# Hyena long-convolution layer followed by a weighted mix of linear adapters

A Trainium2 kernel in raw Bass, and a series of changes to it. Each change is traced through the code, then its result is given.

The kernel works in phases that hand data on through DRAM scratch tensors: `prep` builds the filter's first transform stage in `spec1[B]` and mixes the adapter weights, `front` normalizes and projects `x` and transforms it into `spec1`, `middle` multiplies spectra into `spec3`, and `back` inverts the transform, gates, projects and applies the adapter. Each phase has one instruction queue per engine, and after `prep` `pipelined` interleaves that queue's stages, each running its own lag of tiles behind the step counter. In `middle`, a group is 128 rows of `spec1` for eight batches plus the filter: TensorE writes `psZ`, VectorE forms `m1`, ScalarE swaps the two 64-partition halves into `zs`, GpSimd forms `m2`, and `product` adds them for the inverse matmul. Buffers are explicit slots chosen by tile parity or a similar modulus. Within a phase, semaphores order the engines, through cumulative counts computed from the tile number.

## The inputs

The reference program's inputs, by name, type and shape:

~~~text
L0_attn_x: float32 [8, 2048, 512]
L0_attn_in_proj_w: float32 [512, 1536]
L0_attn_in_proj_b: float32 [1536]
L0_attn_short_w: float32 [512, 1, 3]
L0_attn_short_b: float32 [512]
L0_attn_fw1: float32 [1, 64]
L0_attn_fb1: float32 [64]
L0_attn_fw2: float32 [64, 128]
L0_attn_fb2: float32 [128]
L0_attn_fw3: float32 [128, 1024]
L0_attn_fb3: float32 [1024]
L0_attn_out_w: float32 [512, 512]
L0_attn_out_b: float32 [512]
L0_ffn_W: float32 [32, 512, 512]
L0_ffn_b: float32 [32, 512]
L0_ffn_ids: int32 [8]
L0_ffn_weights: float32 [8]
~~~

## The kernel

This version passes the check below. Parts that the changes do not touch are left out, as marked.

~~~python
from contextlib import ExitStack
import numpy as np
import concourse.bass as bass
from concourse import mybir
F32 = mybir.dt.float32
F32R = mybir.dt.float32r
I32 = mybir.dt.int32
ALU = mybir.AluOpType
ACT = mybir.ActivationFunctionType
P = 128
B = 8
L = 2048
C = 512
CT = C // P
N1H = P
N2 = L // N1H
N = 2 * L
SLOTS = P
ROWS = 2 * SLOTS
KG = 4
GROUPS = SLOTS // KG
GB = B + 1
NIDS = 8
NADAPT = 32
EPS = 1e-5
SUB = 4
def stage_matrices():
# ... lines 28 to 80 left out
    same_sp, cross_sp = same(fsp), cross(fsp)
    same_sp[:, :, 1, 0] = fsp[:, :, 1, 0]
    cross_sp[:, :, :, 0] = 0.0
    def tile(first, rest):
        out = np.zeros((2, KG, N2, 2, KG, N2))
        for g in range(KG):
            out[:, g, :, :, g, :] = first if g == 0 else rest
        return out.reshape(P, P)
    kinds = [(fwd, fsp), (same(fwd), same_sp), (cross(fwd), cross_sp), (inv, isp)]
    mid = np.stack([tile(sp, g) for g, sp in kinds] + [tile(g, g) for g, sp in kinds], axis=1)
    return {
        "pos": np.linspace(0.0, 1.0, L).astype(np.float32).reshape(1, L),
        "s1": in_groups(s1.reshape(N1H, N2, ROWS), 2).astype(np.float32),
        "s1x": in_groups(s1x.reshape(1, ROWS), 1).astype(np.float32),
        "s4": in_groups(s4.reshape(ROWS, N2, N1H), 0).astype(np.float32),
        "mid": mid.astype(np.float32),
        "ident": np.eye(P, dtype=np.float32),
    }
def in_groups(a, axis):
    shape = a.shape
    a = a.reshape(shape[:axis] + (GROUPS, KG, 2) + shape[axis + 1:])
    return np.ascontiguousarray(a.swapaxes(axis + 1, axis + 2)).reshape(shape)
def pipelined(eng, outer, tiles, stages):
    fill = max(lag for _, lag in stages)
    def step(i, s, last):
        for stage, lag in stages:
            t = s - lag
            if t >= tiles and not last:
                stage(i + 1, t - tiles)
            elif 0 <= t < tiles:
                stage(i, t)
    for s in range(fill):
        step(0, s, False)
    def one_pass(i, last):
        for s in range(fill, tiles + fill):
            step(i, s, last)
    one_pass(0, False)
    with eng.Fori(1, outer - 1) as i:
        one_pass(i, False)
    one_pass(outer - 1, True)
def old(b, t, n):
    return not (isinstance(b, int) and b * N2 + t < n)
def hyena_adapter_kernel(nc, x, in_w, in_b, short_w, short_b, fw1, fb1, fw2, fb2, fw3, fb3,
                         out_w, out_b, w_ad, b_ad, ids, weights, consts, out):
    ctx = ExitStack()
    spec1 = nc.dram_tensor("spec1", [GB, ROWS * N2, C], F32, kind="Internal").ap()
    spec3 = nc.dram_tensor("spec3", [B, ROWS * N2, C], F32, kind="Internal").ap()
    gate_t = nc.dram_tensor("gate_t", [B, N2, P, C], F32, kind="Internal").ap()
    first_v = nc.dram_tensor("first_v", [B, C], F32, kind="Internal").ap()
    edge_f = nc.dram_tensor("edge_f", [2, P, N2 * C], F32, kind="Internal").ap()
    ad_wt = nc.dram_tensor("ad_wt", [P, CT * C], F32, kind="Internal").ap()
    ad_bias = nc.dram_tensor("ad_bias", [P, C], F32, kind="Internal").ap()
    def sem(name):
        return ctx.enter_context(nc.semaphore(name))
# ... lines 135 to 138 left out
    def prep():
        with ExitStack() as st:
            def sb(name, shape, dt=F32):
                return st.enter_context(nc.sbuf_tensor(name, shape, dt))
            def ps(name):
                return st.enter_context(nc.psum_tensor(name, [P, C], F32))
            LP = L + 2
# ... lines 146 to 161 left out
            H = sb("H", [P, N2 + 2, C])
# ... lines 163 to 208 left out
            LOADS = 15 * 16
            @block.sync
            def _(sp):
                sp.dma_start(pos[:], consts["pos"].partition_broadcast(64)).then_inc(loaded, 16)
                sp.dma_start(w1c[:], fw1.rearrange("a (p b) -> p (a b)", b=1)).then_inc(loaded, 16)
                sp.dma_start(b1c[:], fb1.rearrange("(p b) -> p b", b=1)).then_inc(loaded, 16)
                sp.dma_start(w2s[:], fw2).then_inc(loaded, 16)
                sp.dma_start(b2c[:], fb2.rearrange("(p b) -> p b", b=1)).then_inc(loaded, 16)
                sp.dma_start(w3[:], fw3).then_inc(loaded, 16)
                sp.dma_start(b3r[:], fb3.rearrange("(a n) -> a n", a=1)).then_inc(loaded, 16)
                with nc.allow_non_contiguous_dma(reason="512 words of bias, once"):
                    sp.dma_start(b3c[:], fb3.rearrange("(c p two) -> p c two", p=P, two=2)[:, :, 1]).then_inc(loaded, 16)
                    sp.dma_start(tapc[:], short_w.rearrange("(c p) a w -> p c (a w)", p=P)).then_inc(loaded, 16)
                    sp.dma_start(sbc[:], short_b.rearrange("(c p) -> p c", p=P)).then_inc(loaded, 16)
                sp.dma_start(tapr[:], short_w.rearrange("(o c) a w -> o (c a w)", o=1).partition_broadcast(P)).then_inc(loaded, 16)
                sp.dma_start(wgt[:], weights.rearrange("(a n) -> a n", a=1).partition_broadcast(P)).then_inc(loaded, 16)
                sp.dma_start(ident[:], consts["ident"]).then_inc(loaded, 16)
                sp.dma_start(s1[:], consts["s1"]).then_inc(loaded, 16)
                sp.dma_start(s1x[:], consts["s1x"]).then_inc(loaded, 16)
                sp.dma_start(idst[:], ids.rearrange("(a n) -> a n", a=1)).then_inc(ids_in, 16)
                sp.wait_ge(ids_in, 16)
                for k in range(NIDS):
                    which = sp.value_load(idst[0:1, k:k + 1], min_val=0, max_val=NADAPT - 1)
                    if k >= 1:
                        sp.wait_ge(w_used, 2 * k)
                    sp.dma_start(wload[:], w_ad[bass.ds(which, 1)].rearrange("a (t p) d -> (a p) t d", p=P)).then_inc(w_in, 16)
                    sp.dma_start(bload[:], b_ad[bass.ds(which, 1)].partition_broadcast(P)).then_inc(w_in, 16)
                for n2 in range(N2):
                    sp.wait_ge(s1_out, 2 * n2 + 2)
                    for j in range(2):
                        sp.dma_start(spec1[B].rearrange("(j p n) c -> n p j c", j=2, n=N2)[n2][:, j, :],
                                     s1o[:, j, :]).then_inc(s1_stored, 16)
                sp.wait_ge(s1_stored, 2 * 16 * N2)
                sp.wait_ge(wt_done, CT)
                sp.dma_start(ad_wt, wt[:].rearrange("p t c -> p (t c)")).then_inc(ad_stored, 16)
                sp.wait_ge(w_used, 2 * NIDS)
                sp.dma_start(ad_bias, bsum[:]).then_inc(ad_stored, 16)
                sp.wait_ge(ad_stored, 32)
            @block.gpsimd
            def _(pool):
                pool.memset(ones[:], 1.0).then_inc(zeroed, 1)
                pool.memset(inside[:], 1.0).then_inc(zeroed, 1)
                pool.wait_ge(zeroed, 2)
                pool.memset(inside[:, 0:1], 0.0).then_inc(zeroed, 1)
                pool.memset(inside[:, LP - 1:LP], 0.0).then_inc(zeroed, 1)
                pool.memset(h2[:, 0:1], 0.0).then_inc(zeroed, 1)
                pool.memset(h2[:, LP - 1:LP], 0.0).then_inc(zeroed, 1)
                pool.memset(ht[:, L:L + 1], 0.0).then_inc(zeroed, 1)
                for ct in range(CT):
                    pool.wait_ge(edge_done, 2 * ct + 2)
                    for q, buf in ((0, edge), (1, edge2)):
                        pool.dma_start(edge_f[q].rearrange("p (n c r) -> c p n r", n=N2, c=CT)[ct], buf[:]).then_inc(edge_stored, 16)
                    pool.wait_ge(edge_stored, 32 * (ct + 1))
            @block.scalar
            def _(act):
                act.wait_ge(loaded, LOADS)
                act.activation(h1[:], pos[:], ACT.Gelu, bias=b1c[:], scale=w1c[:]).then_inc(h1_done, 1)
                for q in range(L // C):
                    act.wait_ge(h2_ps, q + 1)
                    act.activation(h2[:, 1 + q * C:1 + (q + 1) * C], pA[q % 2][:], ACT.Gelu, bias=b2c[:]).then_inc(h2_done, 1)
                for e in range(N2 + 2):
                    act.wait_ge(H_ps, e + 1)
                    act.activation(H[:, e, :], pA[e % 2][:], ACT.Copy).then_inc(H_done, 1)
                for ct in range(CT):
                    if ct >= 1:
                        act.wait_ge(edge_done, 2 * ct)
                    for q in range(L // C):
                        act.wait_ge(ht_ps, ct * (L // C) + q + 1)
                        act.activation(ht[:, q * C:(q + 1) * C], pA[q % 2][:], ACT.Identity,
                                       bias=b3c[:, ct:ct + 1]).then_inc(ht_done, 1)
                for n2 in range(N2):
                    for j in range(2):
                        act.wait_ge(s1_ps, 2 * n2 + j + 1)
                        if n2 >= 1:
                            act.wait_ge(s1_stored, 32 * n2)
                        act.activation(s1o[:, j, :], pB[j][:], ACT.Copy).then_inc(s1_out, 1)
# ... lines 285 to 329 left out
            def _(dve):
# ... lines 331 to 349 left out
                for ct in range(CT):
# ... lines 351 to 358 left out
                    dve.tensor_scalar(edge2[:], cum[:].rearrange("p (r n) -> p n r", n=N2), sbc[:, ct:ct + 1], None,
                                      ALU.mult).then_inc(edge_done, 1)
                for k in range(NIDS):
                    dve.wait_ge(w_in, 32 * (k + 1))
                    if k == 0:
                        dve.tensor_scalar(wsum[:], wload[:], wgt[:, 0:1], None, ALU.mult).then_inc(w_used, 1)
                        dve.tensor_scalar(bsum[:], bload[:], wgt[:, 0:1], None, ALU.mult).then_inc(w_used, 1)
                        continue
                    dve.wait_ge(w_used, 2 * k)
                    dve.scalar_tensor_tensor(wsum[:], wload[:], wgt[:, k:k + 1], wsum[:], ALU.mult, ALU.add).then_inc(w_used, 1)
                    dve.scalar_tensor_tensor(bsum[:], bload[:], wgt[:, k:k + 1], bsum[:], ALU.mult, ALU.add).then_inc(w_used, 1)
                for d in range(CT):
                    dve.wait_ge(wt_ps, d + 1)
                    dve.tensor_copy(wt[:, d, :], pA[d % 2][:]).then_inc(wt_done, 1)
    def front():
        with ExitStack() as st:
            def sb(name, shape, dt=F32):
                return st.enter_context(nc.sbuf_tensor(name, shape, dt))
            def ps(name):
                return st.enter_context(nc.psum_tensor(name, [P, C], F32))
# ... lines 379 to 439 left out
            Q = N2 // SUB
            def tile_no(b, t):
                return b * N2 + t
            def group_no(b, t):
                return b * Q + t // SUB
            @block.sync
            def _(sp):
# ... lines 447 to 453 left out
                sp.wait_ge(w_split, 2)
                sp.dma_start(raw[:, 0:N2 * ROWS], consts["s1"].rearrange("p n r -> p (n r)")).then_inc(w_in, 16)
                def load_x(b, t):
                    if t % SUB:
                        return
                    slot = (t // SUB) % 2
                    sp.wait_ge(x_free, group_no(b, t) + 1)
                    sp.dma_start(xg[:, slot], x[b].rearrange("(p n) c -> p n c", n=N2)[:, t:t + SUB, :]).then_inc(x_in[slot], 16)
                def store(b, t):
                    if t == 0:
                        sp.wait_ge(v_done, tile_no(b, 0) + 1)
# ... lines 465 to 469 left out
                    sp.wait_ge(s_out1, tile_no(b, t) + 1)
                    for j in range(2):
                        sp.dma_start(spec1[b].rearrange("(j p n) c -> j p n c", j=2, n=N2)[j, :, t - SUB + 1:t + 1, :],
                                     s1o[:, slot, j]).then_inc(s_stored[slot], 16)
                def store_x2(b, t):
                    if t % SUB != SUB - 1:
                        return
                    slot = (t // SUB) % 2
                    sp.wait_ge(x2_out, tile_no(b, t) + 1)
                    sp.sem_inc(passed_sp, 1)
                    sp.dma_start(gate_t[b].rearrange("n p c -> p n c")[:, t - SUB + 1:t + 1, :],
                                 gto[:, slot].rearrange("p n c r -> p n (c r)")).then_inc(x2_stored[slot], 16)
                pipelined(sp, B, N2, [(load_x, 0), (store, 8), (store_x2, 10)])
                for slot in range(2):
                    sp.wait_ge(s_stored[slot], 16 * 2 * B * Q // 2)
                    sp.wait_ge(x2_stored[slot], 16 * B * Q // 2)
                sp.wait_ge(v0_out, 16 * B)
            @block.scalar
            def _(act):
                wraw = raw[:, 0:CT * 3 * C].rearrange("p (k c w) -> p k c w", k=CT, w=3)
                act.wait_ge(w_in, 16 * CT)
                act.activation(wvh[:], wraw[:, :, :, 0], ACT.Copy).then_inc(hi_split, 1)
                act.activation(wgh[:], wraw[:, :, :, 2], ACT.Copy).then_inc(hi_split, 1)
                act.wait_ge(w_in, 16 * (CT + 1))
                act.activation(s1h[:].rearrange("p n r -> p (n r)"), raw[:, 0:N2 * ROWS], ACT.Copy).then_inc(hi_split, 1)
                act.wait_ge(small_in, 48)
                def norm(b, t):
                    slot = (t // SUB) % 2
                    act.wait_ge(norm_ready, group_no(b, t) + 1)
                    if old(b, t, 2):
                        act.wait_ge(t_ps, tile_no(b, t) - 1)
                    op = act.activation(xn[:, t % 2], xg[:, slot, t % SUB], ACT.Identity,
                                        bias=shift[:, slot, t % SUB:t % SUB + 1],
                                        scale=rstd[:, slot, t % SUB:t % SUB + 1])
                    op.then_inc(xn_done, 1)
                def nt_high(b, t):
                    g = (t // SUB) % 2
                    act.wait_ge(t_ps, tile_no(b, t) + 1)
                    if old(b, t, 2 * SUB):
                        act.wait_ge(x2_ps, (group_no(b, t) - 1) * SUB)
                    act.activation(nth[:, g, :, (t % SUB) * P:(t % SUB + 1) * P],
                                   psT[t % 2][:].rearrange("p (k r) -> p k r", k=CT), ACT.Copy).then_inc(nt_hi, 1)
                def v_high(b, t):
                    act.wait_ge(v_done, tile_no(b, t) + 1)
                    if old(b, t, 2):
                        act.wait_ge(s_ps, 2 * (tile_no(b, t) - 1))
                    act.activation(vh[:, t % 2], v[:, t % 2], ACT.Copy).then_inc(v_hi, 1)
                def s_copy(b, t):
                    slot = (t // SUB) % 2
                    act.wait_ge(s_ps, 2 * tile_no(b, t) + 1)
                    if t % SUB == 0 and old(b, t, 2 * SUB):
                        act.wait_ge(s_stored[slot], 32 * (b * (Q // 2) + t // (2 * SUB)))
                    act.activation(s1o[:, slot, 0, t % SUB], psS[0][:], ACT.Copy).then_inc(s_out0, 1)
                def x2_copy(b, t):
                    slot, ct = (t // SUB) % 2, t % SUB
                    act.wait_ge(x2_ps, tile_no(b, t) + 1)
                    if ct == 0 and old(b, t, 2 * SUB):
                        act.wait_ge(x2_stored[slot], 16 * (b * (Q // 2) + t // (2 * SUB)))
                    act.activation(gto[:, slot, :, ct, :], psX[ct % 2][:].rearrange("p (n r) -> p n r", n=SUB),
                                   ACT.Identity, bias=bgc[:, ct:ct + 1]).then_inc(x2_out, 1)
                pipelined(act, B, N2, [(nt_high, 2), (v_high, 3), (norm, 1), (x2_copy, 6), (s_copy, 4)])
            @block.gpsimd
            def _(pool):
                pool.memset(power[:], -0.5).then_inc(power_set, 1)
                pool.memset(eps[:], EPS).then_inc(power_set, 1)
                pool.memset(minus[:], -1.0).then_inc(power_set, 1)
                pool.wait_ge(w_split, 3)
                pool.wait_ge(power_set, 3)
                def scalars(b, t):
                    if t % SUB:
                        return
                    slot = (t // SUB) % 2
                    n = group_no(b, t)
                    pool.wait_ge(mv_done, (n + 1) * SUB)
                    if old(b, t, 2 * SUB):
                        pool.wait_ge(xn_done, (n - 1) * SUB)
                    pool.tensor_tensor(rstd[:, slot], mv[:, slot, :, 1], eps[:], ALU.add).then_inc(pow_step, 1)
                    pool.tensor_tensor(shift[:, slot], mv[:, slot, :, 0], minus[:], ALU.mult).then_inc(pow_step, 1)
                    pool.wait_ge(pow_step, 3 * n + 2)
                    pool.tensor_tensor(rstd[:, slot], rstd[:, slot], power[:], ALU.pow).then_inc(pow_step, 1)
                    pool.wait_ge(pow_step, 3 * n + 3)
                    pool.tensor_tensor(shift[:, slot], shift[:, slot], rstd[:, slot], ALU.mult).then_inc(norm_ready, 1)
                def v_low(b, t):
                    pool.wait_ge(v_hi, tile_no(b, t) + 1)
                    pool.tensor_tensor(vl[:, t % 2], v[:, t % 2], vh[:, t % 2].bitcast(F32), ALU.subtract).then_inc(v_lo, 1)
                pipelined(pool, B, N2, [(scalars, 0), (v_low, 3)])
            @block.tensor
            def _(pe):
                pe.wait_ge(w_split, 3)
                pe.wait_ge(small_in, 48)
                def turn(b, t):
                    pe.wait_ge(xn_done, tile_no(b, t) + 1)
                    if old(b, t, 2):
                        pe.wait_ge(nt_lo, tile_no(b, t) - 1)
                    for kt in range(CT):
                        mm = pe.transpose(psT[t % 2][:, kt * P:(kt + 1) * P], xn[:, t % 2, kt * P:(kt + 1) * P], ident[:])
                    mm.then_inc(t_ps, 1)
                def project_v(b, t):
# ... lines 568 to 594 left out
            def _(dve):
# ... lines 596 to 605 left out
                def moments(b, t):
# ... lines 607 to 609 left out
                    n = group_no(b, t)
                    dve.wait_ge(x_in[slot], 16 * (b * (Q // 2) + t // (2 * SUB) + 1))
                    for i in range(SUB):
                        dve.bn_stats(stats[:, slot, i], xg[:, slot, i]).then_inc(bn_step, 1)
# ... lines 614 to 627 left out
                def v_bias(b, t):
# ... lines 629 to 631 left out
                    if t == 2:
                        dve.wait_ge(v0_out, 16 * (b + 1))
                    dve.tensor_tensor(v[:, t % 2], psV[t % 2][:], bvr, ALU.add).then_inc(v_done, 1)
                def s_copy(b, t):
                    slot = (t // SUB) % 2
                    dve.wait_ge(s_ps, 2 * tile_no(b, t) + 2)
# ... lines 638 to 641 left out
    def middle():
        with ExitStack() as st:
            def sb(name, shape, dt=F32):
                return st.enter_context(nc.sbuf_tensor(name, shape, dt))
            def ps(name):
                return st.enter_context(nc.psum_tensor(name, [P, C], F32))
            mats = sb("mats", [P, 8, P])
            xin = sb("m_xin", [P, 2, GB, C])
            spec = sb("m_spec", [P, 2, 2, C])
            zs = sb("m_zs", [P, 2, C])
            m1 = sb("m_m1", [P, 2, C])
            m2 = sb("m_m2", [P, 2, C])
            u = sb("m_u", [P, 2, C])
            wo = sb("m_wo", [P, 2, B, C])
            psZ = [ps(f"m_psZ{i}") for i in range(4)]
            psF = [ps("m_psF0"), ps("m_psF1")]
            psW = [ps("m_psW0"), ps("m_psW1")]
            small_in = sem("m_small_in")
            x_in = [sem(f"m_x_in{i}") for i in range(2)]
            f_ps = sem("m_f_ps")
            f_done = sem("m_f_done")
            z_ps = sem("m_z_ps")
            zs_done = sem("m_zs_done")
            m1_done = sem("m_m1_done")
            m2_done = sem("m_m2_done")
            u_done = sem("m_u_done")
            w_ps = sem("m_w_ps")
# ... lines 669 to 671 left out
            T = 2 * GB
            def group(i, t):
                return i * 2 + t // GB
            def data_no(i, t):
                return group(i, t) * B + t % GB - 1
            def kind(m, i, t):
                first = isinstance(i, int) and i == 0 and t < GB
                return mats[:, m if first else m + 4, :]
            def early(i, t, first_groups=2):
                return isinstance(i, int) and i == 0 and t // GB < first_groups
            @block.sync
            def _(sp):
                sp.dma_start(mats[:], consts["mid"]).then_inc(small_in, 16)
                def load(i, t):
                    if t % GB:
                        return
                    par = t // GB
                    if not early(i, t):
                        sp.wait_ge(z_ps, (group(i, t) - 1) * B)
                    sp.dma_start(xin[:, par], spec1.rearrange("b (g p) c -> g p b c", p=P)[group(i, t)]
                                 if isinstance(i, int) else
                                 spec1.rearrange("b (g p) c -> g p b c", p=P)[bass.ds(group(i, t), 1)].rearrange(
                                     "g p b c -> (g p) b c")).then_inc(x_in[par], 16)
                def store(i, t):
                    if t % GB != GB - 1:
                        return
                    par = t // GB
                    sp.wait_ge(w_out, data_no(i, t) + 1)
                    sp.dma_start(spec3.rearrange("b (g p) c -> g p b c", p=P)[group(i, t)]
                                 if isinstance(i, int) else
                                 spec3.rearrange("b (g p) c -> g p b c", p=P)[bass.ds(group(i, t), 1)].rearrange(
                                     "g p b c -> (g p) b c"), wo[:, par]).then_inc(stored[par], 16)
                pipelined(sp, GROUPS // 2, T, [(load, 0), (store, 2)])
                for par in range(2):
                    sp.wait_ge(stored[par], 16 * GROUPS // 2)
            @block.tensor
            def _(pe):
                pe.wait_ge(small_in, 16)
                def stage2(i, t):
                    par = t // GB
                    if t % GB == 0:
                        pe.wait_ge(x_in[par], 16 * (i + 1))
                        if not early(i, t, 1):
                            pe.wait_ge(f_done, 2 * group(i, t))
                        for m in (1, 2):
                            pe.matmul(psF[m - 1][:], kind(m, i, t), xin[:, par, B, :], start=True, stop=True).then_inc(f_ps, 1)
                        return
                    n = data_no(i, t)
                    if not (early(i, t, 1) and t < 5):
                        pe.wait_ge(zs_done, 2 * (n - 3))
                    pe.matmul(psZ[(t % GB - 1) % 4][:], kind(0, i, t), xin[:, par, t % GB - 1, :],
                              start=True, stop=True).then_inc(z_ps, 1)
                def stage3(i, t):
                    if t % GB == 0:
                        return
                    n = data_no(i, t)
                    k = (t % GB - 1) % 2
                    pe.wait_ge(u_done, n + 1)
                    if not (early(i, t, 1) and t < 3):
                        pe.wait_ge(w_out, n - 1)
                    pe.matmul(psW[k][:], kind(3, i, t), u[:, k, :], start=True, stop=True).then_inc(w_ps, 1)
                pipelined(pe, GROUPS // 2, T, [(stage2, 0), (stage3, 3)])
            @block.scalar
            def _(act):
                def spectrum(i, t):
                    if t % GB:
                        return
                    par = t // GB
                    for m in range(2):
                        act.wait_ge(f_ps, 2 * group(i, t) + m + 1)
                        if m == 0 and not early(i, t):
                            act.wait_ge(u_done, (group(i, t) - 1) * B)
                        act.activation(spec[:, par, m, :], psF[m][:], ACT.Copy).then_inc(f_done, 1)
                def swap(i, t):
                    if t % GB == 0:
                        return
                    k = (t % GB - 1) % 2
                    act.wait_ge(m1_done, data_no(i, t) + 1)
                    if not (early(i, t, 1) and t < 3):
                        act.wait_ge(m2_done, data_no(i, t) - 1)
                    for half in range(2):
                        act.activation(zs[(1 - half) * 64:(2 - half) * 64, k, :], psZ[(t % GB - 1) % 4][half * 64:(half + 1) * 64, :],
                                       ACT.Copy).then_inc(zs_done, 1)
                def out_copy(i, t):
                    if t % GB == 0:
                        return
                    par, b = t // GB, t % GB - 1
                    act.wait_ge(w_ps, data_no(i, t) + 1)
                    if b == 0 and not early(i, t):
                        act.wait_ge(stored[par], 16 * i)
                    act.activation(wo[:, par, b, :], psW[b % 2][:], ACT.Copy).then_inc(w_out, 1)
                pipelined(act, GROUPS // 2, T, [(spectrum, 0), (swap, 0), (out_copy, 3)])
            @block.gpsimd
            def _(pool):
                def cross_part(i, t):
                    if t % GB == 0:
                        return
                    par, b = t // GB, t % GB - 1
                    n = data_no(i, t)
                    if b == 0:
                        pool.wait_ge(f_done, 2 * group(i, t) + 2)
                    if not (early(i, t, 1) and b < 2):
                        pool.wait_ge(u_done, n - 1)
                    pool.wait_ge(zs_done, 2 * n + 2)
                    pool.tensor_tensor(m2[:, b % 2, :], zs[:, b % 2, :], spec[:, par, 1, :], ALU.mult).then_inc(m2_done, 1)
                pipelined(pool, GROUPS // 2, T, [(cross_part, 0)])
            @block.vector
            def _(dve):
                def same_part(i, t):
                    if t % GB == 0:
                        return
                    par, b = t // GB, t % GB - 1
                    n = data_no(i, t)
                    dve.wait_ge(z_ps, n + 1)
                    if b == 0:
                        dve.wait_ge(f_done, 2 * group(i, t) + 2)
                    if not (early(i, t, 1) and b < 2):
                        dve.wait_ge(u_done, n - 1)
                    dve.tensor_tensor(m1[:, b % 2, :], psZ[b % 4][:], spec[:, par, 0, :], ALU.mult).then_inc(m1_done, 1)
                def product(i, t):
                    if t % GB == 0:
                        return
                    b = t % GB - 1
                    n = data_no(i, t)
                    dve.wait_ge(m1_done, n + 1)
                    dve.wait_ge(m2_done, n + 1)
                    if not (early(i, t, 1) and b < 2):
                        dve.wait_ge(w_ps, n - 1)
                    dve.tensor_tensor(u[:, b % 2, :], m1[:, b % 2, :], m2[:, b % 2, :], ALU.add).then_inc(u_done, 1)
                pipelined(dve, GROUPS // 2, T, [(same_part, 0), (product, 1)])
    def back():
        with ExitStack() as st:
            def sb(name, shape, dt=F32):
                return st.enter_context(nc.sbuf_tensor(name, shape, dt))
            def ps(name):
                return st.enter_context(nc.psum_tensor(name, [P, C], F32))
# ... lines 808 to 818 left out
            D = 4
# ... lines 820 to 876 left out
            def no(b, t):
                return b * N2 + t
            @block.sync
            def _(sp):
                sp.dma_start(s4[:], consts["s4"].rearrange("(j p) n r -> p j n r", p=P)).then_inc(small_in, 16)
                for q in range(2):
                    sp.dma_start(edge[:, q], edge_f[q].rearrange("p (n c) -> p n c", n=N2)).then_inc(small_in, 16)
                with nc.allow_non_contiguous_dma(reason="4096 words, once"):
                    for ct in range(CT):
                        sp.dma_start(v0[:, ct], first_v.rearrange("b (c p) -> c p b", p=P)[ct]).then_inc(small_in, 16)
                sp.dma_start(bor[:], out_b.rearrange("(a c) -> a c", a=1).partition_broadcast(P)).then_inc(small_in, 16)
                sp.dma_start(bfr[:], ad_bias).then_inc(small_in, 16)
                sp.dma_start(ident[:], consts["ident"]).then_inc(small_in, 16)
                sp.dma_start(raw[:], out_w.rearrange("(k p) c -> p k c", p=P)).then_inc(raw_in, 16)
                sp.wait_ge(lo_split, 1)
                sp.dma_start(raw[:], ad_wt.rearrange("p (k c) -> p k c", k=CT)).then_inc(raw_in, 16)
                def load_conv(b, t):
                    if old(b, t, 2):
                        sp.wait_ge(c_ps, no(b, t) - 1)
                    sp.dma_start(fin[:, t % 2], spec3[b].rearrange("(j p n) c -> n p j c", j=2, n=N2)[t]).then_inc(f_in[t % 2], 16)
                def load_gate(b, t):
                    if old(b, t, 2):
                        sp.wait_ge(o_done, no(b, t) - 1)
                    sp.dma_start(gin[:, t % 2], gate_t[b, t].rearrange("p (c r) -> p c r", c=CT)).then_inc(g_in[t % 2], 16)
                def load_x(b, t):
                    if old(b, t, D):
                        sp.wait_ge(y_done, no(b, t) - D + 1)
                    sp.dma_start(xin[:, t % D], x[b].rearrange("(p n) c -> n p c", n=N2)[t]).then_inc(x_in[t % D], 16)
                pipelined(sp, B, N2, [(load_conv, 0), (load_gate, 0), (load_x, 0)])
            @block.gpsimd
            def _(pool):
                pool.memset(power[:], -0.5).then_inc(power_set, 1)
                pool.memset(eps[:], EPS).then_inc(power_set, 1)
                pool.memset(minus[:], -1.0).then_inc(power_set, 1)
                pool.wait_ge(small_in, 16 * 10)
                pool.wait_ge(power_set, 3)
                def scalars(b, t):
                    pool.wait_ge(mv_done, no(b, t) + 1)
                    if old(b, t, 2):
                        pool.wait_ge(z_done, no(b, t) - 1)
                    r, m = rstd[:, t % 2:t % 2 + 1], shift[:, t % 2:t % 2 + 1]
                    pool.tensor_tensor(r, mv[:, 1:2], eps[:], ALU.add).then_inc(pow_step, 1)
                    pool.tensor_tensor(m, mv[:, 0:1], minus[:], ALU.mult).then_inc(pow_step, 1)
                    pool.wait_ge(pow_step, 3 * no(b, t) + 2)
                    pool.tensor_tensor(r, r, power[:], ALU.pow).then_inc(pow_step, 1)
                    pool.wait_ge(pow_step, 3 * no(b, t) + 3)
                    pool.tensor_tensor(m, m, r, ALU.mult).then_inc(norm_ready, 1)
                def correct(b, t):
                    if old(b, t, 2):
                        pool.wait_ge(o_done, no(b, t) - 1)
                    pool.sem_inc(passed_pool, 1)
                    v0b = v0[:, :, b:b + 1] if isinstance(b, int) else v0[:, :, bass.ds(b, 1)]
                    pool.tensor_tensor(corr[:, t % 2].rearrange("p (c r) -> p c r", c=CT),
                                       edge[:, 0, t].rearrange("p (c r) -> p c r", c=CT),
                                       v0b.to_broadcast([P, CT, P]), ALU.mult).then_inc(corr_step, 1)
                    pool.wait_ge(corr_step, no(b, t) + 1)
                    pool.tensor_tensor(corr[:, t % 2], corr[:, t % 2], edge[:, 1, t], ALU.add).then_inc(corr_done, 1)
                def bias_y(b, t):
                    pool.wait_ge(y_done, no(b, t) + 1)
                    if old(b, t, 2):
                        pool.wait_ge(res_done, no(b, t) - 1)
                    pool.tensor_tensor(yb[:, t % 2], y[:, t % 2], bfr[:], ALU.add).then_inc(yb_done, 1)
                pipelined(pool, B, N2, [(scalars, 2), (bias_y, 2), (correct, 0)])
            @block.scalar
            def _(act):
                act.wait_ge(raw_in, 16)
                act.activation(woh[:], raw[:], ACT.Copy).then_inc(hi_split, 1)
                act.wait_ge(raw_in, 32)
                act.activation(wfh[:], raw[:], ACT.Copy).then_inc(hi_split, 1)
                def o_high(b, t):
                    act.wait_ge(o_done, no(b, t) + 1)
                    if old(b, t, 2):
                        act.wait_ge(o_ps, no(b, t) - 1)
                    act.activation(oh[:, t % 2], o[:], ACT.Copy).then_inc(o_hi, 1)
                def norm(b, t):
                    act.wait_ge(norm_ready, no(b, t) + 1)
                    if old(b, t, 2):
                        act.wait_ge(t_ps, no(b, t) - 1)
                    act.activation(z[:, t % 2], y[:, t % 2], ACT.Identity, bias=shift[:, t % 2:t % 2 + 1],
                                   scale=rstd[:, t % 2:t % 2 + 1]).then_inc(z_done, 1)
                def z_high(b, t):
                    act.wait_ge(t_ps, no(b, t) + 1)
                    if old(b, t, 2):
                        act.wait_ge(ff_ps, no(b, t) - 1)
                    act.activation(zh[:, t % 2], psT[t % 2][:], ACT.Copy).then_inc(z_hi, 1)
                def store(b, t):
                    act.wait_ge(res_done, no(b, t) + 1)
                    act.dma_start(out[b].rearrange("(p n) c -> n p c", n=N2)[t], res[:, t % 2]).then_inc(out_stored[t % 2], 16)
                pipelined(act, B, N2, [(o_high, 1), (norm, 2), (z_high, 3), (store, 5)])
                for i in range(2):
                    act.wait_ge(out_stored[i], 16 * B * N2 // 2)
            @block.tensor
            def _(pe):
                pe.wait_ge(small_in, 16 * 10)
                pe.wait_ge(lo_split, 2)
                def conv(b, t):
                    pe.wait_ge(f_in[t % 2], 16 * (b * (N2 // 2) + t // 2 + 1))
                    if old(b, t, 2):
                        pe.wait_ge(a_done, no(b, t) - 1)
                    for ct in range(CT):
                        for j in range(2):
                            mm = pe.matmul(psC[t % 2][:, ct * P:(ct + 1) * P], fin[:, t % 2, j, ct * P:(ct + 1) * P],
                                           s4[:, j, t, :], start=(j == 0), stop=(j == 1))
                    mm.then_inc(c_ps, 1)
                def project(b, t):
                    pe.wait_ge(o_lo, no(b, t) + 1)
                    if old(b, t, 2):
                        pe.wait_ge(y_done, no(b, t) - 1)
                    for ct in range(CT):
                        mm = mm3(pe, psO[t % 2][:], oh[:, t % 2, ct * P:(ct + 1) * P], ol[:, t % 2, ct * P:(ct + 1) * P],
                                 woh[:, ct], wol[:, ct], ct == 0, ct == CT - 1)
                    mm.then_inc(o_ps, 1)
                def turn(b, t):
                    pe.wait_ge(z_done, no(b, t) + 1)
                    if old(b, t, 2):
                        pe.wait_ge(z_lo, no(b, t) - 1)
                    for ct in range(CT):
                        mm = pe.transpose(psT[t % 2][:, ct * P:(ct + 1) * P], z[:, t % 2, ct * P:(ct + 1) * P], ident[:])
                    mm.then_inc(t_ps, 1)
                def adapt(b, t):
                    pe.wait_ge(z_lo, no(b, t) + 1)
                    if old(b, t, 2):
                        pe.wait_ge(res_done, no(b, t) - 1)
                    for ct in range(CT):
                        mm = mm3(pe, psF[t % 2][:], zh[:, t % 2, ct * P:(ct + 1) * P], zl[:, t % 2, ct * P:(ct + 1) * P],
                                 wfh[:, ct], wfl[:, ct], ct == 0, ct == CT - 1)
                    mm.then_inc(ff_ps, 1)
                pipelined(pe, B, N2, [(conv, 1), (project, 2), (turn, 3), (adapt, 4)])
            @block.vector
            def _(dve):
                for k, (hi, lo) in enumerate(((woh, wol), (wfh, wfl))):
                    dve.wait_ge(hi_split, k + 1)
                    dve.tensor_tensor(lo[:], raw[:], hi[:].bitcast(F32), ALU.subtract).then_inc(lo_split, 1)
                def bias_x(b, t):
                    dve.wait_ge(x_in[t % D], 16 * (b * (N2 // D) + t // D + 1))
                    dve.tensor_tensor(xin[:, t % D], xin[:, t % D], bor[:], ALU.add).then_inc(xb_done, 1)
                def gate(b, t):
                    dve.wait_ge(corr_done, no(b, t) + 1)
                    dve.wait_ge(c_ps, no(b, t) + 1)
                    dve.tensor_tensor(corr[:, t % 2], psC[t % 2][:], corr[:, t % 2], ALU.add).then_inc(a_done, 1)
                    dve.wait_ge(a_done, no(b, t) + 1)
                    dve.wait_ge(g_in[t % 2], 16 * (b * (N2 // 2) + t // 2 + 1))
                    if old(b, t, 1):
                        dve.wait_ge(o_lo, no(b, t))
                    dve.tensor_tensor(o[:], corr[:, t % 2], gin[:, t % 2].rearrange("p c r -> p (c r)"),
                                      ALU.mult).then_inc(o_done, 1)
                def o_low(b, t):
                    dve.wait_ge(o_hi, no(b, t) + 1)
                    dve.tensor_tensor(ol[:, t % 2], o[:], oh[:, t % 2].bitcast(F32), ALU.subtract).then_inc(o_lo, 1)
                def residual(b, t):
                    dve.wait_ge(o_ps, no(b, t) + 1)
                    dve.wait_ge(xb_done, no(b, t) + 1)
                    if old(b, t, 2):
                        dve.wait_ge(yb_done, no(b, t) - 1)
                        dve.wait_ge(z_done, no(b, t) - 1)
                    dve.tensor_tensor(y[:, t % 2], psO[t % 2][:], xin[:, t % D], ALU.add).then_inc(y_done, 1)
                    dve.wait_ge(y_done, no(b, t) + 1)
                    dve.bn_stats(stats[:], y[:, t % 2]).then_inc(bn_step, 1)
# ... lines 1035 to 1042 left out
                def finish(b, t):
                    dve.wait_ge(ff_ps, no(b, t) + 1)
                    dve.wait_ge(yb_done, no(b, t) + 1)
                    if old(b, t, 2):
                        dve.wait_ge(out_stored[t % 2], 16 * (b * (N2 // 2) + t // 2))
                    dve.tensor_tensor(res[:, t % 2], psF[t % 2][:], yb[:, t % 2], ALU.add).then_inc(res_done, 1)
                pipelined(dve, B, N2, [(bias_x, 0), (gate, 1), (o_low, 1), (residual, 2), (z_low, 3), (finish, 4)])
    prep()
# ... lines 1051 to 1053 left out
_INS = ['L0_attn_x', 'L0_attn_in_proj_w', 'L0_attn_in_proj_b', 'L0_attn_short_w', 'L0_attn_short_b', 'L0_attn_fw1',
        'L0_attn_fb1', 'L0_attn_fw2', 'L0_attn_fb2', 'L0_attn_fw3', 'L0_attn_fb3', 'L0_attn_out_w', 'L0_attn_out_b',
        'L0_ffn_W', 'L0_ffn_b', 'L0_ffn_ids', 'L0_ffn_weights']
def kernel(**inputs):
# ... lines 1058 to 1061 left out
    for name in _INS:
        a = np.ascontiguousarray(inputs[name])
        arrays[f"in_{name}_dram"] = a
        args.append(nc.dram_tensor(f"in_{name}_dram", a.shape, mybir.dt.from_np(a.dtype), kind="ExternalInput").ap())
    for name, a in stage_matrices().items():
        a = np.ascontiguousarray(a)
        arrays[f"const_{name}_dram"] = a
        consts[name] = nc.dram_tensor(f"const_{name}_dram", a.shape, mybir.dt.from_np(a.dtype), kind="ExternalInput").ap()
    out = nc.dram_tensor("out_0_dram", (B, L, C), F32, kind="ExternalOutput").ap()
# ... lines 1071 to 1074 left out
~~~

## The check

Each version is built for the chip and then run in the instruction-level simulator with its race detector on. The run must end, and the outputs must be finite and agree with the reference within bounds. A version can fail by a data race (a PSUM bank conflict among them), a semaphore race, a deadlock, NaN or inf, wrong values, a read of memory that it has not written, or a refusal by the build. The simulator fills memory that was never written with NaN and refuses most reads of bytes that still belong to an earlier tile.

## Change 1, to the kernel above

~~~diff
--- before.py
+++ after.py
@@ -653,7 +653,7 @@
             m2 = sb("m_m2", [P, 2, C])
             u = sb("m_u", [P, 2, C])
             wo = sb("m_wo", [P, 2, B, C])
-            psZ = [ps(f"m_psZ{i}") for i in range(4)]
+            psZ = [ps("m_psZ0"), ps("m_psZ1")]
             psF = [ps("m_psF0"), ps("m_psF1")]
             psW = [ps("m_psW0"), ps("m_psW1")]
             small_in = sem("m_small_in")
@@ -717,9 +717,10 @@
                             pe.matmul(psF[m - 1][:], kind(m, i, t), xin[:, par, B, :], start=True, stop=True).then_inc(f_ps, 1)
                         return
                     n = data_no(i, t)
-                    if not (early(i, t, 1) and t < 5):
-                        pe.wait_ge(zs_done, 2 * (n - 3))
-                    pe.matmul(psZ[(t % GB - 1) % 4][:], kind(0, i, t), xin[:, par, t % GB - 1, :],
+                    if not (early(i, t, 1) and t < 3):
+                        pe.wait_ge(m1_done, n - 1)
+                        pe.wait_ge(zs_done, 2 * (n - 1))
+                    pe.matmul(psZ[(t % GB - 1) % 2][:], kind(0, i, t), xin[:, par, t % GB - 1, :],
                               start=True, stop=True).then_inc(z_ps, 1)
                 def stage3(i, t):
                     if t % GB == 0:
@@ -746,11 +747,11 @@
                     if t % GB == 0:
                         return
                     k = (t % GB - 1) % 2
-                    act.wait_ge(m1_done, data_no(i, t) + 1)
+                    act.wait_ge(z_ps, data_no(i, t) + 1)
                     if not (early(i, t, 1) and t < 3):
                         act.wait_ge(m2_done, data_no(i, t) - 1)
                     for half in range(2):
-                        act.activation(zs[(1 - half) * 64:(2 - half) * 64, k, :], psZ[(t % GB - 1) % 4][half * 64:(half + 1) * 64, :],
+                        act.activation(zs[(1 - half) * 64:(2 - half) * 64, k, :], psZ[k][half * 64:(half + 1) * 64, :],
                                        ACT.Copy).then_inc(zs_done, 1)
                 def out_copy(i, t):
                     if t % GB == 0:
@@ -787,7 +788,7 @@
                         dve.wait_ge(f_done, 2 * group(i, t) + 2)
                     if not (early(i, t, 1) and b < 2):
                         dve.wait_ge(u_done, n - 1)
-                    dve.tensor_tensor(m1[:, b % 2, :], psZ[b % 4][:], spec[:, par, 0, :], ALU.mult).then_inc(m1_done, 1)
+                    dve.tensor_tensor(m1[:, b % 2, :], psZ[b % 2][:], spec[:, par, 0, :], ALU.mult).then_inc(m1_done, 1)
                 def product(i, t):
                     if t % GB == 0:
                         return
~~~

The change cuts `psZ` from four banks to two, makes `stage2` wait on `m1_done` and `zs_done`, and starts `swap` on `z_ps` instead of `m1_done`. Two things are to be checked: whether `stage2` overwrites a `psZ` bank only after both `same_part` and `swap` have read its previous tile, and whether `swap` and `same_part` are kept from accessing one `psZ` bank at the same time.

`stage2` for data tile n writes bank n % 2, because a group has eight tiles and parity carries over. From n = 2 on it waits for `m1_done` at n - 1 and `zs_done` at 2 * (n - 1). `same_part` increments `m1_done` once per tile and `swap` increments `zs_done` once per half, so both counts mean that tile n - 2 has been read by both. The overwrite is ordered.

The two readers of one tile are another matter. At n = 0 the matmul into `psZ[0]` raises `z_ps` to 1. `swap` waits for just that and copies partitions 0-63 of `psZ[0]` on ScalarE. `same_part` waits for `z_ps` at 1 and `f_done` at 2, then reads all 128 partitions on VectorE. `f_done` comes from `spectrum`, which stands before `swap` on ScalarE, so it does not cover the swap copies, and `swap` waits for nothing from `same_part`.

Both reads may run together in one bank. The Trainium skill's page "PSUM — Partial Sum Buffer" counts two engines reading the same bank and quadrant as a collision, so the first tile already races.

Verdict: it fails with a data race.

Result: the version failed with a data race.

~~~text
PsumBankConflict: PSUM bank conflict (core 0): DVE READ(m_psZ0) and the earlier Activation READ(m_psZ0) both use PSUM bank 0, partitions 0-31, and nothing orders them: the earlier instruction is Activation instruction #717 and engine DVE is only synchronized with Activation instructions through #716. Two engines may not access one 2048-byte PSUM bank within the same 32-partition quadrant at the same time, reads included and whether or not their bytes overlap (here partitions 0-63 on Activation and 0-127 on DVE): the bank is one single-ported RAM per partition and the hardware does not arbitrate. On trn2 the NEFF runs to completion and NRT reports TRAINIUM_NC_ERROR_TYPE_PSUM_COLLISION (NRT_EXEC_COMPLETED_WITH_ERR, code 1004), a colliding read can return corrupted data and a colliding Activation or DVE write is mostly dropped; measured for every pairing of a PE write, an Activation read or write and a DVE read or write in one block, clean across quadrants and across banks. Order the two with a semaphore wait, or put them on different banks. (neuron-cc's scheduler fences such pairs, in a pass concourse does not run; Tile serializes the accesses to each PSUM bank.)
[cut]
~~~

## Change 2, to the kernel above

~~~diff
--- before.py
+++ after.py
@@ -931,12 +931,15 @@
                                        v0b.to_broadcast([P, CT, P]), ALU.mult).then_inc(corr_step, 1)
                     pool.wait_ge(corr_step, no(b, t) + 1)
                     pool.tensor_tensor(corr[:, t % 2], corr[:, t % 2], edge[:, 1, t], ALU.add).then_inc(corr_done, 1)
+                def bias_x(b, t):
+                    pool.wait_ge(x_in[t % D], 16 * (b * (N2 // D) + t // D + 1))
+                    pool.tensor_tensor(xin[:, t % D], xin[:, t % D], bor[:], ALU.add).then_inc(xb_done, 1)
                 def bias_y(b, t):
                     pool.wait_ge(y_done, no(b, t) + 1)
                     if old(b, t, 2):
                         pool.wait_ge(res_done, no(b, t) - 1)
                     pool.tensor_tensor(yb[:, t % 2], y[:, t % 2], bfr[:], ALU.add).then_inc(yb_done, 1)
-                pipelined(pool, B, N2, [(scalars, 2), (bias_y, 2), (correct, 0)])
+                pipelined(pool, B, N2, [(scalars, 1), (correct, 0), (bias_x, 0), (bias_y, 1)])
             @block.scalar
             def _(act):
                 act.wait_ge(raw_in, 16)
@@ -962,7 +965,7 @@
                 def store(b, t):
                     act.wait_ge(res_done, no(b, t) + 1)
                     act.dma_start(out[b].rearrange("(p n) c -> n p c", n=N2)[t], res[:, t % 2]).then_inc(out_stored[t % 2], 16)
-                pipelined(act, B, N2, [(o_high, 1), (norm, 2), (z_high, 3), (store, 5)])
+                pipelined(act, B, N2, [(norm, 1), (o_high, 0), (z_high, 1), (store, 3)])
                 for i in range(2):
                     act.wait_ge(out_stored[i], 16 * B * N2 // 2)
             @block.tensor
~~~

The change defines a `bias_x` on the GpSimd queue of `back` and gives the GpSimd and ScalarE pipelines new lags and stage orders. Two things are to be checked: whether each `xin` slot receives `bor` exactly once, with one `xb_done` increment per tile, and whether the ScalarE order of `norm` and `o_high` closes no wait cycle with the VectorE order of `o_low` and `residual`.

The GpSimd list gains `(bias_x, 0)`, while the VectorE list still begins `[(bias_x, 0), (gate, 1), (o_low, 1), (residual, 2)`. For tile 0 each `bias_x` waits only for `x_in[0]` at 16, which one load satisfies. Each reads `xin[:, 0]`, adds `bor` and writes the slot back. GpSimd's step 0 holds only `correct` and `bias_x`, with no wait on VectorE's add, and VectorE has none on GpSimd's. The slot is updated by two unordered engines, and `xb_done` rises by two per tile.

ScalarE's step 1 issues `norm` of tile 0 ahead of `o_high` of tile 1. `norm` needs `norm_ready`, hence `scalars` and `mv_done`, the statistics of the `y` that `residual` of tile 0 writes and passes to `bn_stats`. On VectorE that `residual` stands behind `o_low` of tile 1, which waits for `o_hi` at 2, from the `o_high` stuck behind `norm`. The circle closes, a second fault. Its waits begin after step 0, where both adds to `xin` are already issued, so the race on `xin` is met first.

Verdict: it fails with a data race.

Result: the version failed with a data race.

~~~text
RaceCondition: Single-core race (core 0)
READ(b_xin) without proper synchronization with prior op WRITE(b_xin) which is DVE instruction #1273, but this READ is only synchronized with DVE instructions through #1271.
Prior Instruction I-10914 : DVE TensorTensor wait:S[b_x_in0]>=16 out=[dt.float32@b_xin_set:[[2048, 128], [1, 512]]] in=[dt.float32@b_xin_set:[[2048, 128], [1, 512]], dt.float32@bor_set:[[512, 128], [1, 512]]] op=AluOpType.add  update:S[b_xb_done]++1
Current Instruction I-7031 :  PL TensorTensor wait:S[b_x_in0]>=16 out=[dt.float32@b_xin_set:[[2048, 128], [1, 512]]] in=[dt.float32@b_xin_set:[[2048, 128], [1, 512]], dt.float32@bor_set:[[512, 128], [1, 512]]] op=AluOpType.add  update:S[b_xb_done]++1
~~~

## Change 3, to the kernel above

~~~diff
--- before.py
+++ after.py
@@ -653,7 +653,7 @@
             m2 = sb("m_m2", [P, 2, C])
             u = sb("m_u", [P, 2, C])
             wo = sb("m_wo", [P, 2, B, C])
-            psZ = [ps(f"m_psZ{i}") for i in range(4)]
+            psZ = [ps("m_psZ0"), ps("m_psZ1")]
             psF = [ps("m_psF0"), ps("m_psF1")]
             psW = [ps("m_psW0"), ps("m_psW1")]
             small_in = sem("m_small_in")
@@ -717,9 +717,10 @@
                             pe.matmul(psF[m - 1][:], kind(m, i, t), xin[:, par, B, :], start=True, stop=True).then_inc(f_ps, 1)
                         return
                     n = data_no(i, t)
-                    if not (early(i, t, 1) and t < 5):
-                        pe.wait_ge(zs_done, 2 * (n - 3))
-                    pe.matmul(psZ[(t % GB - 1) % 4][:], kind(0, i, t), xin[:, par, t % GB - 1, :],
+                    if not (early(i, t, 1) and t < 3):
+                        pe.wait_ge(m1_done, n - 1)
+                        pe.wait_ge(zs_done, 2 * (n - 1))
+                    pe.matmul(psZ[(t % GB - 1) % 2][:], kind(0, i, t), xin[:, par, t % GB - 1, :],
                               start=True, stop=True).then_inc(z_ps, 1)
                 def stage3(i, t):
                     if t % GB == 0:
@@ -750,7 +751,7 @@
                     if not (early(i, t, 1) and t < 3):
                         act.wait_ge(m2_done, data_no(i, t) - 1)
                     for half in range(2):
-                        act.activation(zs[(1 - half) * 64:(2 - half) * 64, k, :], psZ[(t % GB - 1) % 4][half * 64:(half + 1) * 64, :],
+                        act.activation(zs[(1 - half) * 64:(2 - half) * 64, k, :], psZ[k][half * 64:(half + 1) * 64, :],
                                        ACT.Copy).then_inc(zs_done, 1)
                 def out_copy(i, t):
                     if t % GB == 0:
@@ -787,7 +788,7 @@
                         dve.wait_ge(f_done, 2 * group(i, t) + 2)
                     if not (early(i, t, 1) and b < 2):
                         dve.wait_ge(u_done, n - 1)
-                    dve.tensor_tensor(m1[:, b % 2, :], psZ[b % 4][:], spec[:, par, 0, :], ALU.mult).then_inc(m1_done, 1)
+                    dve.tensor_tensor(m1[:, b % 2, :], psZ[b % 2][:], spec[:, par, 0, :], ALU.mult).then_inc(m1_done, 1)
                 def product(i, t):
                     if t % GB == 0:
                         return
~~~

The change cuts `psZ` from four banks to two and makes `stage2` wait on `m1_done` and `zs_done` for the tile two back, while `swap` still waits on `m1_done`. Two things are to be checked: whether those counts cover both readers of a `psZ` bank before `stage2` overwrites it, and whether the shorter lead leaves no wait cycle among `stage2`, `same_part`, `swap`, `product` and `stage3`.

A group has eight data tiles, so tile n uses bank n % 2 in `stage2`, `same_part` and `swap`. `same_part` increments `m1_done` once per tile, `swap` increments `zs_done` once per half. From n = 2 on, waiting for n - 1 and 2 * (n - 1) means that both have read tile n - 2. Between the readers, `swap` waits for `m1_done` at n + 1, raised when `same_part` completes, so VectorE and ScalarE do not meet in a bank.

For a cycle, follow the waits back. `stage2` of n needs `same_part` and `swap` of n - 2. These need `stage2` of n - 2, `product` of n - 4 (`u_done` at n - 3) and `cross_part` of n - 4 (`m2_done` at n - 3). That `product` needs `w_ps` at n - 5, from `stage3` of n - 6, which TensorE issues earlier because `stage3` trails by three steps.

`stage3` for index t runs in step t + 3. Its `product` stands behind `same_part` of t + 1, whose matmul TensorE issued in step t + 1. On ScalarE, `swap` of t + 1 stands behind `out_copy` of t - 3, whose `stage3` TensorE issued in step t. The `f_done` that a group's first tile waits for comes from the filter matmuls one step before that tile's. Every wait leads to an earlier TensorE step, so none closes a circle.

Verdict: it passes the check.

Result: the version passed the check.
